# A change to a kernel

A Trainium2 kernel in Tile. Each change is traced through the code before it is run; then its result is given, and at the end why.

## The inputs

From the reference program:

~~~python
kernel_name = 'mk_gnn_resnorm_d1_gnn_r8_36cd62'
_drawn_inputs = setup_inputs
def setup_inputs(seed: int=0):
    np.random.seed(seed)
    _w = jnp.asarray
    def _rec_inputs():
        import jax
        import jax.numpy as jnp
        _gk = jax.random.key(seed)
        x = -0.000202 + 1 * jax.random.normal(jax.random.fold_in(_gk, 1), (12500, 128), jnp.float32)
        _s = jax.random.randint(jax.random.fold_in(_gk, 2), (100000,), 0, 12500, jnp.int32)
        _d = jax.random.randint(jax.random.fold_in(_gk, 3), (100000,), 0, 12500, jnp.int32)
        _loop = jnp.arange(12500, dtype=jnp.int32)
        src = jnp.concatenate([_s, _d, _loop])
        dst = jnp.concatenate([_d, _s, _loop])
        _o = jnp.argsort(dst, stable=True)
        src = src[_o]
        dst = dst[_o]
        edge_attr_128 = -4.21973e-05 + 0.999841 * jax.random.normal(jax.random.fold_in(_gk, 11), (212500, 128), jnp.float32)
        return (x, src, dst, edge_attr_128)
    x, src, dst, edge_attr_128 = _rec_inputs()
    def _L0_gnn_setup():
        import jax, jax.numpy as jnp
        import numpy as np
        NUM_HEADS = 8
        BN_EPS = 1e-05
        ATTN_EPS = 1e-06
        key = jax.random.key(seed)
        N, E, D = (6250, 75000, 128)
        ks = jax.random.split(key, 7)
        s = 1.0 / np.sqrt(D).astype(np.float32)
        return {'x': jax.random.normal(ks[0], (N, D), jnp.float32), 'edge_attr': jax.random.normal(ks[1], (E, D), jnp.float32), 'WQ': jax.random.normal(ks[2], (D, D), jnp.float32) * s, 'WK': jax.random.normal(ks[3], (D, D), jnp.float32) * s, 'WV': jax.random.normal(ks[4], (D, D), jnp.float32) * s, 'WE': jax.random.normal(ks[5], (D, D), jnp.float32) * s, 'bn_gamma': jnp.ones((D,), jnp.float32), 'bn_beta': jnp.zeros((D,), jnp.float32), 'edge_index': jax.random.randint(ks[6], (2, E), 0, N, dtype=jnp.int32)}
    _L0_gnn_all = _L0_gnn_setup()
    _L0_gnn_in = {k: v for k, v in _L0_gnn_all.items() if k in ('WQ', 'WK', 'WV', 'WE', 'bn_gamma', 'bn_beta')}
    del _L0_gnn_all
    return {'x': x, 'src': src, 'dst': dst, 'edge_attr_128': edge_attr_128, 'L0_gnn_WQ': _L0_gnn_in['WQ'], 'L0_gnn_WK': _L0_gnn_in['WK'], 'L0_gnn_WV': _L0_gnn_in['WV'], 'L0_gnn_WE': _L0_gnn_in['WE'], 'L0_gnn_bn_gamma': _L0_gnn_in['bn_gamma'], 'L0_gnn_bn_beta': _L0_gnn_in['bn_beta']}
def setup_inputs(seed=0):
    import zlib
    import numpy as np
    out = dict(_drawn_inputs(seed))
    spreads = {'L0_gnn_bn_gamma': (1.0, 0.2), 'L0_gnn_bn_beta': (0.0, 0.1)}
    factors = {}
    for name, (base, spread) in spreads.items():
        noise = np.random.default_rng([zlib.crc32(name.encode()), seed]).standard_normal(out[name].shape)
        drawn = base * np.exp(spread * noise) if base else spread * noise
        out[name] = jnp.asarray(drawn.astype(out[name].dtype))
    for name, factor in factors.items():
        out[name] = (out[name] * factor).astype(out[name].dtype)
    return out
~~~

## The kernel

This version passes the check below.

~~~python
from contextlib import ExitStack
import concourse.bass as bass
import concourse.tile as tile
from concourse import mybir
from concourse.bass import ds
from concourse._compat import with_exitstack
F32 = mybir.dt.float32
BF16 = mybir.dt.bfloat16
U8 = mybir.dt.uint8
I32 = mybir.dt.int32
AF = mybir.ActivationFunctionType
OP = mybir.AluOpType
AX = mybir.AxisListType
ET = mybir.EngineType
P = 128
H = 8
DH = 16
W = P + H
G = 8
U = 4
WN = 64
CH = 512
NSLOT = 8
NX = 8
EARLY = 4
RUN = 64
FIRST_ROW = 8
ROW_LAG = 3
ROW_STREAMS = (("SP", 16),)
RQ = 4
LAST = [3, 2]
def plan(N, T):
    n, r = divmod(T - sum(LAST), U)
    sizes = [U] * n + [r] * (r > 0) + list(LAST)
    assert n > 1 and len(sizes) % 2 == 0
    starts = [sum(sizes[:g]) for g in range(len(sizes))]
    cuts = list(range(0, N - 64, CH)) + [N - 64, N]
    due = {}
    thr = [0.0] * len(sizes)
    for j, c in enumerate(cuts[1:]):
        need = (c + (64 if c < N - CH else 24)) * T
        g = next((g for g, t in enumerate(starts) if t * N >= need), None)
        if g is not None:
            due.setdefault(g, []).append(j)
            thr[g] = float(c)
    return sizes, starts, cuts, due, thr
def row_plan(sizes):
    full = sizes.count(U) // 2
    used, plan_ = set(), []
    for _, n in ROW_STREAMS:
        groups, end = [], 0
        while True:
            end += P
            g = FIRST_ROW + -(-end // n) - 1 + ROW_LAG
            while g in used:
                g += 1
            if g >= full:
                break
            used.add(g)
            groups.append(g)
        plan_.append(groups)
    return plan_
def row_table(sp, sizes, starts):
    import numpy as np
    out = []
    for (_, n), groups in zip(ROW_STREAMS, row_plan(sizes)):
        ids = np.concatenate([sp[:, starts[2 * g] + G - 1] for g in groups])
        blocks = -(-len(ids) // (P * n))
        pad = np.zeros((blocks * P * n,), np.int32)
        pad[:len(ids)] = ids
        out.append(pad.reshape(blocks, P, n).transpose(1, 0, 2).reshape(P, blocks * n))
    return np.ascontiguousarray(np.concatenate(out, axis=1))
@with_exitstack
def gnn_kernel(
    ctx: ExitStack,
    tc: tile.TileContext,
    x: bass.AP,
    xT: bass.AP,
    src: bass.AP,
    rsrc: bass.AP,
    dst: bass.AP,
    dstb: bass.AP,
    eaT: bass.AP,
    wq: bass.AP,
    wk: bass.AP,
    wv: bass.AP,
    we: bass.AP,
    gamma: bass.AP,
    beta: bass.AP,
    thr: bass.AP,
    out: bass.AP,
    slow_only: bool = False,
):
    nc = tc.nc
    N, D = out.shape
    T = src.shape[1]
    NW = dstb.shape[1]
    usizes, ustarts, cuts, due, _ = plan(N, T)
    NG = NW // 2
    sizes = [usizes[2 * g] + usizes[2 * g + 1] for g in range(NG)]
    starts = [ustarts[2 * g] for g in range(NG)]
    NCH = len(cuts) - 1
    assert D == P and NW == len(usizes)
    ctx.enter_context(tc.manual_schedule())
    consts = ctx.enter_context(tc.tile_pool(name="consts", bufs=1))
    dram = ctx.enter_context(tc.tile_pool(name="dram", bufs=1, space=bass.MemoryType.DRAM))
    rows = ctx.enter_context(tc.tile_pool(name="rows", bufs=1))
    lps = ExitStack()
    pps = ExitStack()
    psp = pps.enter_context(tc.tile_pool(name="psum", bufs=1, space=bass.MemoryType.PSUM))
    wp = lps.enter_context(tc.tile_pool(name="work", bufs=2))
    tps = ExitStack()
    tab = tps.enter_context(tc.tile_pool(name="table", bufs=1))
    late = []
    kvd = dram.tile([N, 2 * P], F32, name="kvd")
    relT = dram.tile([T, P], BF16, name="relT")
    small_ps = psp.tile([P, 4, P], F32, name="ps_m", bufs=1)
    sum_ps = psp.tile([P, 4 * P], F32, name="ps_a", bufs=1)
    iota_ps, spare_ps = small_ps[:, 2, :], sum_ps[:, W:W + P]
    def exp_ps(g):
        c = (g % 2) * G * H
        return small_ps[:, 3, c:c + G * H].rearrange("p (t h) -> p t h", h=H)
    nxg = min(NX, sum(k == G for k in sizes))
    srcs = consts.tile([P, T], I32, name="srcs")
    nc.scalar.dma_start(srcs[:, :nxg * G], src[:, :nxg * G])
    w_kv = consts.tile([P, 2 * P], F32, name="w_kv")
    nc.sync.dma_start(w_kv[:, :P], wk)
    nc.sync.dma_start(w_kv[:, P:], wv)
    hx = consts.tile([P, N + P], F32, name="hx")
    cut = RUN * U
    loaded = [0]
    def load_xT(upto):
        while loaded[0] < min(upto, N):
            c = loaded[0]
            n = min(512 if c < 1024 else 1024, N - c)
            nc.sync.dma_start(hx[:, c:c + n], xT[:, c:c + n])
            loaded[0] += n
    load_xT(1024)
    base_i = consts.tile([P, NW], I32, name="base_i")
    rel_i = consts.tile([P, T], I32, name="rel_i")
    rel = rel_i.bitcast(F32)
    w_q = consts.tile([P, P], F32, name="w_q")
    w_e = consts.tile([P, P], F32, name="w_e")
    gb = consts.tile([P, 2], F32, name="gb")
    def load_rest():
        nc.scalar.dma_start(base_i, bass.AP(tensor=dstb.tensor, offset=dstb.offset, ap=[[0, P], [1, NW]]))
        nc.scalar.dma_start(rel_i[:, :cut], dst[:, :cut])
        nc.scalar.dma_start(row_ids, rsrc)
        nc.scalar.dma_start(w_q, wq)
        nc.scalar.dma_start(w_e, we)
        nc.scalar.dma_start(srcs[:, nxg * G:cut], src[:, nxg * G:cut])
    def load_last():
        nc.scalar.dma_start(rel_i[:, cut:], dst[:, cut:])
        nc.scalar.dma_start(srcs[:, cut:], src[:, cut:])
        nc.scalar.dma_start(gb[:, 0:1], gamma)
        nc.scalar.dma_start(gb[:, 1:2], beta)
    io_i = wp.tile([P, 4, P], I32, name="xt", bufs=2)[:, 0, :]
    nc.gpsimd.iota(io_i, pattern=[[1, P]], base=0, channel_multiplier=0)
    pi_i = consts.tile([P, 1], I32, name="pi_i")
    nc.gpsimd.iota(pi_i, pattern=[[0, 1]], base=0, channel_multiplier=1)
    nc.vector.tensor_copy(iota_ps, io_i)
    piota = consts.tile([P, 1], F32, name="piota")
    nc.vector.tensor_copy(piota, pi_i)
    ident = consts.tile([P, P], F32, name="ident")
    nc.vector.tensor_scalar(ident, iota_ps, piota, None, op0=OP.is_equal)
    wiota = consts.tile([P, 1], F32, name="wiota")
    nc.vector.tensor_copy(wiota[:WN], piota[:WN])
    nc.vector.tensor_scalar(wiota[WN:], piota[WN:], float(-WN), None, op0=OP.add)
    cent = consts.tile([P, P], F32, name="cent")
    nc.vector.tensor_scalar(cent, ident, -1.0 / P, None, op0=OP.add)
    ones = consts.tile([P, 1], F32, name="ones")
    nc.vector.memset(ones, 1.0)
    ones_row = consts.tile([1, P], F32, name="ones_row")
    nc.vector.memset(ones_row, 1.0)
    eps = consts.tile([P, 1], F32, name="eps")
    nc.vector.memset(eps, 1e-5)
    nc.vector.memset(hx[:, N:], 0.0)
    stats = consts.tile([P, NCH, 6], F32, name="stats")
    KV, XG, SLOT, PAIR = {}, {}, {}, {}
    free = list(range(NSLOT))
    pending = list(range(nxg, NG))
    table = [False]
    steady = [False]
    def slot(i):
        return rows.tile([P, 2 * G * P], F32, name=f"slot{i}")
    def kv_view(g, t):
        SLOT[g] = t[0]
        v = t[1].rearrange("p (g d) -> p g d", d=2 * P)
        KV[g] = lambda a, b, c, n=P: (v[:, a:b, c:c + n] if g not in by_row or b < G else
                                      by_row[g][:, :, c:c + n])
    def gather(out, table, e):
        return nc.gpsimd.indirect_dma_start(out=out, out_offset=None, in_=table,
                                            in_offset=bass.IndirectOffsetOnAxis(ap=srcs[:, e:e + 1], axis=0))
    queued = []
    def issue(n=0):
        while len(queued) > n:
            f, *a = queued.pop(0)
            f(*a)
    def pace(step):
        if queued:
            f, *a = queued.pop(0)
            tc.add_manual_dep(f(*a).ins, step.ins.name,
                              mybir.DependencyInfo(mybir.DependencyClass.Sync, mybir.DependencyReason.DATA),
                              reason="pace")
    by_row, fill = {}, {}
    cols = 0
    for (_, n), groups in zip(ROW_STREAMS, row_plan(usizes)):
        tot = len(groups) * P
        for q in range(-(-tot // n)):
            at = (q % P, cols + q // P * n, min(n, tot - q * n))
            fill.setdefault(FIRST_ROW + q, []).append(at + (groups, q * n))
        cols += -(-tot // (P * n)) * n
        by_row.update({g: None for g in groups})
    row_ids = consts.tile([P, cols], I32, name="row_ids")
    kvb = kvd.bitcast(U8).rearrange("n d -> (n d)")
    def parts(g, a, b):
        return [(a, b - 1), (b - 1, b)] if g in by_row and b == G else [(a, b)]
    def fetch_rows(g):
        for p, c, n, groups, at in fill.get(g, []):
            _, offs = nc.values_load_multi_w_load_instructions(
                row_ids[p:p + 1, c:c + n], engines=(ET.SP,), min_val=0, max_val=(N - 1) * 8 * P,
                skip_runtime_bounds_check_because="node ids")
            for r, off in enumerate(offs, at):
                k = groups[r // P]
                if r % P == 0:
                    by_row[k] = late[0].tile([P, 1, 2 * P], F32, name="byrow", bufs=2)
                nc.sync.dma_start(by_row[k][r % P:r % P + 1, 0, :].bitcast(U8), kvb[ds(off, 8 * P)].unsqueeze(0))
    def load_kv():
        while free and pending and table[0]:
            g = pending.pop(0)
            i = free.pop(0)
            kv_view(g, (i, slot(i)))
            for j in range(sizes[g] - (g in by_row)):
                queued.append((gather, KV[g](j, j + 1, 0, 2 * P).rearrange("p a d -> p (a d)"), kvd,
                               starts[g] + j))
            if not steady[0]:
                issue()
    for g in range(nxg):
        if g % 2 == 0:
            PAIR[g // 2] = free.pop(0)
            t = slot(PAIR[g // 2])
        XG[g] = t[:, (g % 2) * G * P:(g % 2 + 1) * G * P].rearrange("p (g d) -> p g d", d=P)
        for j in range(G):
            queued.append((gather, XG[g][:, j, :], x, g * G + j))
    for _ in range(11):
        f, *a = queued.pop(0)
        f(*a)
    turn = [0]
    def evac(o, i, act=None):
        turn[0] += 1
        if act or (act is None and turn[0] % 2):
            return nc.scalar.activation(o, i, AF.Copy)
        return nc.vector.tensor_copy(o, i)
    def wide():
        t = psp.tile([P, 4, P], F32, name=("ps_e", "ps_q")[turn[0] % 2], bufs=2)
        return t.rearrange("p (a b) d -> p a (b d)", b=2)
    def turned():
        return psp.tile([P, 4, P], F32, name="ps_t", bufs=2)
    XT = {}
    def turn_x(g, a, act=None):
        XT[g, a] = wp.tile([P, 4, P], F32, name="xt", bufs=2)
        ps = turned()
        for j in range(4):
            nc.tensor.transpose(ps[:, j, :], XG[g][:, a + j, :], ident)
        evac(XT[g, a], ps, act)
    def project(g, a, ps_kv, act=None):
        for c in (0, 2):
            ps = ps_kv()
            for j in (0, 1):
                nc.tensor.matmul(ps[:, j, :], XT[g, a][:, c + j, :], w_kv, start=True, stop=True)
            evac(KV[g](a + c, a + c + 2, 0, 2 * P), ps, act)
        if a and (g % 2 or g == nxg - 1):
            free.append(PAIR[g // 2])
            load_kv()
    def within(f, g):
        return f(g) if 0 <= g < NG else None
    runs = []
    for w, k in enumerate(usizes):
        if runs and runs[-1][2] == k and runs[-1][1] - runs[-1][0] < RUN:
            runs[-1][1] = w + 1
        else:
            runs.append([w, w + 1, k])
    def vw(a, r):
        return a[:, ustarts[r[0]]:ustarts[r[0]] + (r[1] - r[0]) * r[2]].rearrange("p (g k) -> p g k", k=r[2])
    def bc(a, r):
        return a[:, r[0]:r[1], None].to_broadcast([P, r[1] - r[0], r[2]])
    base_f = consts.tile([P, NW], F32, name="base_f")
    lim = consts.tile([P, NW], F32, name="lim")
    keep = consts.tile([P, NG], F32, name="keep")
    carry = consts.tile([P, NG], F32, name="carry")
    def locate():
        nc.vector.tensor_copy(base_f, base_i)
        nc.vector.tensor_sub(lim[:, :NW - 1], base_f[:, 1:], base_f[:, :NW - 1])
        nc.vector.memset(lim[:, NW - 1:], float(P))
        of = lim.rearrange("p (g h) -> p g h", h=2)
        for h in (0, 1):
            r = slice(h * WN, (h + 1) * WN)
            nc.vector.tensor_scalar(keep[r], of[r, :, h], wiota[r], None, op0=OP.is_gt)
            nc.vector.tensor_scalar(carry[r], of[r, :, h], wiota[r], None, op0=OP.is_equal)
        nc.vector.tensor_scalar(lim, lim, WN - 0.5, None, op0=OP.min)
    def place(r):
        nc.vector.tensor_copy(vw(rel, r), vw(rel_i, r))
        nc.vector.tensor_tensor(vw(rel, r), vw(rel, r), bc(base_f, r), op=OP.subtract)
        end = ustarts[r[0]] + (r[1] - r[0]) * r[2]
        for t in range(ustarts[r[0]], end, P):
            n = min(P, end - t)
            ps = spare_ps
            nc.tensor.transpose(ps[:n], rel[:, t:t + n], ident)
            row = wp.tile([P, P], BF16, name="relrow", bufs=2)
            nc.vector.tensor_copy(row[:n], ps[:n])
            nc.scalar.dma_start(relT[t:t + n, :], row[:n])
    RB = {}
    def load_quad(q):
        t = late[0].tile([P, RQ, U * P], BF16, name="rbq", bufs=2)
        for h in (0, 1):
            at = ustarts[2 * RQ * q + h] * P
            nc.sync.dma_start(t[h * WN:(h + 1) * WN], bass.AP(
                tensor=relT.tensor, offset=relT.offset + at, ap=[[0, WN], [G * P, RQ], [1, U * P]]))
        for k in range(RQ):
            RB[RQ * q + k] = t[:, k, :]
    quads = range(-(-2 * FIRST_ROW // RQ), sizes.count(G) // RQ)
    def load_rel(g):
        if g // RQ in quads:
            return
        RB[g] = wp.tile([P, U * P], BF16, name="rb", bufs=3)
        for h in (0, 1):
            t, n = ustarts[2 * g + h], usizes[2 * g + h]
            nc.sync.dma_start(RB[g][h * WN:(h + 1) * WN, :n * P],
                              bass.AP(tensor=relT.tensor, offset=relT.offset + t * P, ap=[[0, WN], [1, n * P]]))
    mv = consts.tile([P, 2], F32, name="mv")
    ab = consts.tile([P, 2], F32, name="ab")
    def norm_factors():
        nc.vector.bn_aggr(mv, stats)
        nc.scalar.activation(ab[:, 0:1], mv[:, 1:2], AF.Sqrt, bias=eps)
        nc.vector.reciprocal(ab[:, 0:1], ab[:, 0:1])
        nc.vector.tensor_mul(ab[:, 0:1], ab[:, 0:1], gb[:, 0:1])
        nc.vector.tensor_mul(ab[:, 1:2], ab[:, 0:1], mv[:, 0:1])
        nc.vector.tensor_sub(ab[:, 1:2], gb[:, 1:2], ab[:, 1:2])
    warm = consts.tile([P, 1], F32, name="warm")
    bad = consts.tile([P, len(runs) + 1], F32, name="bad")
    bad_i = consts.tile([1, 1], I32, name="bad_i")
    def check(i):
        if i < len(runs):
            tmp = wp.tile([P, 4, P], F32, name="xt", bufs=2).rearrange("p a b -> p (a b)")[:, :RUN * U] \
                .rearrange("p (g k) -> p g k", k=U)
            r = runs[i]
            v = tmp[:, :r[1] - r[0], :r[2]]
            nc.vector.tensor_tensor(v, vw(rel, r), bc(lim, r), op=OP.is_gt)
            nc.vector.scalar_tensor_tensor(v, vw(rel, r), 0.0, v, op0=OP.is_lt, op1=OP.add,
                                           accum_out=bad[:, i:i + 1])
        elif i == len(runs):
            t, thr_s = (wp.tile([P, 4, P], F32, name="xt", bufs=2).rearrange("p a b -> p (a b)")[0:1, :NW]
                        for _ in range(2))
            assert NW <= 4 * P
            nc.sync.dma_start(thr_s, thr)
            nc.vector.memset(bad[:, i:], 0.0)
            nc.vector.tensor_tensor(t, base_f[0:1, :], thr_s, op=OP.is_lt)
            nc.vector.tensor_reduce(bad[0:1, i:], t, axis=AX.X, op=OP.add)
        elif i == len(runs) + 1:
            t = wp.tile([P, 1], F32, name="bad1", bufs=1)
            nc.vector.tensor_reduce(t, bad, axis=AX.X, op=OP.add)
            if slow_only:
                nc.vector.memset(t, 1.0)
            ps = spare_ps
            nc.tensor.matmul(ps[0:1, 0:1], t, ones, start=True, stop=True)
            nc.vector.tensor_copy(bad_i, ps[0:1, 0:1])
    B4 = 4 * P
    NY = -(-N // B4)
    XR = {}
    todo = list(range(NY))
    def width(i):
        return min(B4, N - i * B4)
    def load_x():
        t = slot(free.pop(0))
        for k in range(4):
            if todo:
                i = todo.pop(0)
                XR[i] = t[:, k * B4:(k + 1) * B4]
                nc.sync.dma_start(XR[i][:, :width(i)], xT[:, i * B4:i * B4 + width(i)])
    EA, OH, OT, Q3, XW, BASE, MSG, QE, OS, AT, AGG, WT, PW = ({} for _ in range(13))
    def nt(g):
        return sizes[g]
    def halves(g):
        return [(0, usizes[2 * g]), (usizes[2 * g], nt(g))]
    def load(g):
        n = nt(g)
        EA[g] = wp.tile([P, G, P], F32, name="ea", bufs=3)
        nc.sync.dma_start(EA[g][:, :n, :].rearrange("p a b -> p (a b)"),
                          eaT[:, starts[g] * P:(starts[g] + n) * P])
    def project_main(g):
        half = [tab.tile([P, 4, 2 * P], F32, name="t", bufs=4) for _ in range(2)]
        KV[g] = lambda a, b, c, n=P: half[a // 4][:, a % 4:a % 4 + b - a, c:c + n]
        turn_x(g, 0, True)
        turn_x(g, 4, True)
        yield
        for a in (0, 4):
            project(g, a, lambda: turned().rearrange("p (a b) d -> p a (b d)", b=2), True)
            yield
    def q_window(g):
        _, BASE[g] = nc.values_load_multi_w_load_instructions(
            base_i[0:1, 2 * g:2 * g + 2], engines=(ET.Activation,), min_val=0, max_val=N,
            skip_runtime_bounds_check_because="node ids")
        XW[g] = wp.tile([P, P], F32, name="xw", bufs=8)
        for h in (0, 1):
            nc.scalar.activation(XW[g][:, h * WN:(h + 1) * WN], hx[:, ds(BASE[g][h], WN)], AF.Copy)
    def onehot(g):
        n, m = usizes[2 * g], usizes[2 * g + 1]
        t = wp.tile([P, U * P + U * WN], F32, name="oh", bufs=2)
        one = t[:, :n * P].rearrange("p (a b) -> p a b", b=P)
        two = t[:, U * P:U * P + m * WN].rearrange("p (a b) -> p a b", b=WN)
        OH[g] = [one[:, j, :] for j in range(n)] + [two[:, j, :] for j in range(m)]
        r = rel[:, starts[g]:starts[g] + nt(g)]
        nc.vector.tensor_tensor(one, iota_ps[:, None, :].to_broadcast([P, n, P]),
                                r[:, :n, None].to_broadcast([P, n, P]), op=OP.is_equal)
        nc.vector.tensor_scalar(one[:, :, WN], r[:, :n], lim[:, 2 * g:2 * g + 1], None, op0=OP.is_equal)
        nc.vector.tensor_tensor(two, iota_ps[:, None, :WN].to_broadcast([P, m, WN]),
                                r[:, n:, None].to_broadcast([P, m, WN]), op=OP.is_equal)
    def turned_onehot(g):
        OT[g] = wp.tile([P, U * P], BF16, name="ot", bufs=2)
        if usizes[2 * g] == usizes[2 * g + 1] == U:
            nc.vector.tensor_scalar(OT[g], RB[g], wiota, None, op0=OP.is_equal)
        else:
            for h in (0, 1):
                r, m = slice(h * WN, (h + 1) * WN), usizes[2 * g + h] * P
                nc.vector.tensor_scalar(OT[g][r, :m], RB[g][r, :m], wiota[r], None, op0=OP.is_equal)
    PQ, QR = {}, {}
    def q_mm(g):
        PQ[g] = small_ps[:, 0, :]
        return nc.tensor.matmul(PQ[g], XW[g], w_q, start=True, stop=True)
    def q_hi(g):
        Q3[g] = wp.tile([P, 3, P], BF16, name="q3", bufs=2)
        nc.scalar.activation(Q3[g][:, 0, :], PQ[g], AF.Copy, scale=0.25)
    def q_mid(g):
        QR[g] = wp.tile([P, P], F32, name="qr", bufs=1)
        nc.vector.scalar_tensor_tensor(QR[g], PQ[g], 0.25, Q3[g][:, 0, :], op0=OP.mult, op1=OP.subtract)
        nc.scalar.activation(Q3[g][:, 1, :], QR[g], AF.Copy)
    def q_lo(g):
        nc.vector.tensor_sub(Q3[g][:, 2, :], QR[g], Q3[g][:, 1, :])
    def ehqe(g):
        QE[g], WT[g] = [], []
        for a, b in halves(g):
            eh = psp.tile([P, U * P], F32, name="ps_e", bufs=2)[:, :(b - a) * P]
            nc.tensor.matmul(eh, w_e, EA[g][:, a:b, :].rearrange("p a b -> p (a b)"), start=True, stop=True)
            t = wp.tile([P, U * P], F32, name="wt", bufs=2)
            nc.scalar.activation(t[:, :(b - a) * P], eh, AF.Copy)
            WT[g].append(t)
            QE[g].append(psp.tile([P, U * P], F32, name="ps_q", bufs=2)[:, :(b - a) * P])
        for k in range(3):
            for h, (a, b) in enumerate(halves(g)):
                r = slice(h * WN, (h + 1) * WN)
                nc.tensor.matmul(QE[g][h], Q3[g][r, k, :], OT[g][r, :(b - a) * P], start=(k == 0), stop=(k == 2))
    def both(g, h):
        a, b = halves(g)[h]
        t = WT[g][h][:, :(b - a) * P]
        nc.vector.tensor_tensor(t, t, QE[g][h], op=OP.mult)
    def turn_back(g):
        PW[g] = []
        for h, (a, b) in enumerate(halves(g)):
            ps = turned()
            for j in range(b - a):
                nc.tensor.transpose(ps[:, j, :], WT[g][h][:, j * P:(j + 1) * P], ident)
            PW[g].append(ps)
    PR, SS, RZ = {}, {}, {}
    def products(g):
        PR[g] = wp.tile([P, G, P], F32, name="p", bufs=1)
        for i, (a, b) in enumerate(halves(g)):
            for c, d in parts(g, a, b):
                nc.vector.tensor_tensor(PR[g][:, c:d, :], KV[g](c, d, 0), PW[g][i][:, c - a:d - a, :], op=OP.mult)
    def scores(g):
        n = nt(g)
        SS[g] = wp.tile([P, G, H], F32, name="s", bufs=1)
        nc.vector.tensor_reduce(SS[g][:, :n, :], PR[g][:, :n, :].rearrange("p t (h d) -> p t h d", d=DH),
                                axis=AX.X, op=OP.add)
    def clip_exp(g):
        n = nt(g)
        nc.vector.tensor_scalar(SS[g][:, :n, :], SS[g][:, :n, :], 5.0, -5.0, op0=OP.min, op1=OP.max)
        MSG[g] = wp.tile([P, G, W], F32, name="msg", bufs=2)
        nc.scalar.activation(exp_ps(g)[:, :n, :], SS[g][:, :n, :], AF.Exp)
        nc.scalar.activation(MSG[g][:, :n, P:], SS[g][:, :n, :], AF.Exp)
    def message(g):
        for a, b in (halves(g) if g < nxg and g not in SLOT else parts(g, 0, sizes[g])):
            nc.vector.tensor_tensor(
                MSG[g][:, a:b, :P].rearrange("p t (h d) -> p t h d", d=DH),
                KV[g](a, b, P).rearrange("p t (h d) -> p t h d", d=DH),
                exp_ps(g)[:, a:b, :, None].to_broadcast([P, b - a, H, DH]), op=OP.mult)
        if g in SLOT:
            free.append(SLOT[g])
            load_kv()
    def gather_sum(g):
        AGG[g] = sum_ps[:, :W]
        n = usizes[2 * g]
        for j in [*range(n - 1), *range(n, nt(g)), n - 1]:
            if g and j == n - 1:
                nc.tensor.matmul(AGG[g][0:1, :], carry[WN:, g - 1:g], OS[g - 1][WN:], start=False, stop=False)
            nc.tensor.matmul(AGG[g][WN if j >= n else 0:], OH[g][j], MSG[g][:, j, :], start=(j == 0),
                             stop=(j == n - 1))
    def sums_out(g):
        OS[g] = wp.tile([P, W], F32, name="os", bufs=2)
        nc.scalar.activation(OS[g], AGG[g], AF.Copy)
    def denom(g):
        RZ[g] = wp.tile([P, H], F32, name="rz", bufs=2)
        nc.vector.tensor_scalar(RZ[g], OS[g][:, P:], 1e-6, None, op0=OP.add)
    def recip(g):
        nc.vector.reciprocal(RZ[g], RZ[g])
    def attn(g):
        AT[g] = wp.tile([P, P], F32, name="at", bufs=1)
        nc.vector.scalar_tensor_tensor(
            AT[g].rearrange("p (h d) -> p h d", d=DH), OS[g][:, :P].rearrange("p (h d) -> p h d", d=DH),
            keep[:, g:g + 1], RZ[g][:, :, None].to_broadcast([P, H, DH]), op0=OP.mult, op1=OP.mult)
    NEW = {}
    def add_x(g):
        NEW[g] = ps = (psp.tile([P, 4, P], F32, name="ps_t", bufs=2)[:, 0, :] if NG - 3 <= g < NG - 1 else
                       small_ps[:, 1, :])
        nc.tensor.matmul(ps, AT[g], ident, start=True, stop=False)
        return nc.tensor.matmul(ps, ident, XW[g], start=False, stop=True)
    def x_out(g):
        for h in (0, 1):
            nc.scalar.activation(hx[:, ds(BASE[g][h], WN)], NEW[g][:, h * WN:(h + 1) * WN], AF.Copy)
    def bn_part(j):
        nc.vector.bn_stats(stats[:, j, :], hx[:, cuts[j]:cuts[j + 1]])
    NB = -(-N // P)
    def table_rows(b):
        t = tab.tile([P, 4, 2 * P], F32, name="t", bufs=4)
        for q in range(b, min(b + 4, NB), 2):
            ps = wide()
            m = min(2, NB - q)
            for i in range(m):
                n = min(P, N - (q + i) * P)
                nc.tensor.matmul(ps[:n, i, :], hx[:, (q + i) * P:(q + i) * P + n], w_kv, start=True, stop=True)
            fl = min(m, N // P - q)
            if fl:
                step = evac(t[:, q - b:q - b + fl, :], ps[:, :fl, :])
            if fl < m:
                nc.vector.tensor_copy(t[:n, q - b + fl, :], ps[:n, fl, :])
        full = min(4, N // P - b)
        if full > 0:
            nc.sync.dma_start(kvd[b * P:(b + full) * P, :].rearrange("(c p) d -> p c d", p=P), t[:, :full, :])
        if b + 4 > N // P and N % P:
            r0 = N // P * P
            nc.sync.dma_start(kvd[r0:N, :], t[:N - r0, N // P - b, :])
        while len(queued) > max(0, nxg * G - 11 - 11 * (b // 4 + 1) // 5):
            pace(step)
    NQ = -(-NB // 4)
    early = min(EARLY, nxg)
    piece = {}
    for k in range(2 * early):
        piece.setdefault(3 + k * (NQ - 4) // (2 * early), []).append((k // 2, 4 * (k % 2)))
    def both_halves(g):
        both(g, 0)
        both(g, 1)
    steps = [[(locate,)], [(place, runs[0])], [(q_window, 0), (q_window, 1)], [(q_mm, 0), (q_hi, 0)],
             [(q_mid, 0), (load_rel, 0)], [(q_lo, 0), (load, 0)], [(q_mm, 1), (q_hi, 1), (load_rel, 1)],
             [(q_mid, 1), (q_window, 2)], [(q_lo, 1), (load_rel, 2)], [(load, 1)], [(turned_onehot, 0)],
             [(turned_onehot, 1)], [], [(ehqe, 0), (both_halves, 0)], [(turn_back, 0), (q_mm, 2), (q_hi, 2)],
             [(q_mid, 2)]]
    first_step = NQ - len(steps) - 1
    assert first_step > 3 and max(piece) < first_step + 14
    for q in range(NQ):
        load_xT((q + 5) * 4 * P)
        if q == 2:
            load_rest()
        for g, a in piece.get(q, []):
            if a == 0:
                i = free.pop(0)
                kv_view(g, (i, slot(i)))
            turn_x(g, a)
        table_rows(4 * q)
        for g, a in piece.get(q, []):
            project(g, a, wide)
        k = q - first_step
        if 0 <= k < len(steps):
            for f, *a in steps[k]:
                f(*a)
    while queued:
        f, *a = queued.pop(0)
        f(*a)
    table[0] = True
    load_kv()
    ehqe(1)
    onehot(0)
    within(load, 2)
    turned_onehot(2)
    load_rel(3)
    q_window(3)
    load_rel(4)
    load(3)
    done = set()
    first_check, every = NG // 8, max(1, NG // (2 * len(runs) + 4))
    assert first_check + every * (len(runs) + 1) < NG
    steady[0] = True
    def bn_parts(a, b):
        for w in range(a, b):
            for j in due.get(w, []):
                bn_part(j)
                done.add(j)
    AHEAD = [0, 1, 2, 3, 4, 5, 6, 12, 18]
    RING = ["ps_e", "ps_e", "ps_q", "ps_q", "ps_t", "ps_t", "ps_a", "ps_m"]
    def blocks(i):
        n = width(i)
        return [(k, min(P, n - k * P)) for k in range(-(-n // P))]
    def part_of_x(i, ps):
        for k, m in blocks(i):
            nc.tensor.matmul(ps[:m, k, :], XR[i][:, k * P:k * P + m], cent, start=(k == 0), stop=False)
    PX = {}
    def ahead(i):
        if i in AHEAD:
            r = RING[i % len(RING)]
            PX[i] = psp.tile([P, 4, P], F32, name=r, bufs=RING.count(r))
            part_of_x(i, PX[i])
    for g in range(NG):
        within(load, g + 4)
        within(load_rel, g + 5)
        if (g + 6) % RQ == 0 and (g + 6) // RQ in quads:
            load_quad((g + 6) // RQ)
        fetch_rows(g)
        within(products, g)
        if g == NG - 1:
            ahead(2)
            ahead(3)
        within(both_halves, g + 1)
        step = within(add_x, g - 3)
        step = within(q_mm, g + 3) or step
        if step is not None and queued:
            pace(step)
        issue()
        within(gather_sum, g - 1)
        if g + 1 < nxg and g + 1 not in SLOT:
            for _ in project_main(g + 1):
                pass
        if g == NG - 2:
            ahead(0)
            ahead(1)
        within(turn_back, g + 1)
        within(scores, g)
        within(clip_exp, g)
        within(q_hi, g + 3)
        within(x_out, g - 3)
        within(sums_out, g - 1)
        within(q_lo, g + 2)
        within(denom, g - 2)
        within(recip, g - 2)
        within(attn, g - 2)
        within(q_window, g + 4)
        within(turned_onehot, g + 3)
        within(ehqe, g + 2)
        within(q_mid, g + 3)
        if g == NG - 1:
            add_x(g - 2)
        within(message, g)
        within(onehot, g + 1)
        if g == 2:
            load_last()
        for r in runs[1:]:
            if g == max(4, r[0] // 2 - 12):
                place(r)
        if g >= first_check and (g - first_check) % every == 0:
            check((g - first_check) // every)
        while free and todo and not pending:
            load_x()
        if g == NG - 2:
            flag = [nc.values_load(bad_i[0:1, 0:1], min_val=0, max_val=1 << 20,
                                   skip_runtime_bounds_check_because="a count")]
        bn_parts(2 * g - 5, 2 * g - 3)
        if g == 4:
            nc.vector.tensor_scalar(row_ids, row_ids, 8 * P, None, op0=OP.mult)
        if g == FIRST_ROW - 1:
            tps.close()
            late.append(tps.enter_context(tc.tile_pool(name="late", bufs=1)))
    last = NG - 1
    nc.scalar.activation(warm, eps, AF.Sqrt)
    gather_sum(last)
    x_out(last - 2)
    denom(last - 1)
    recip(last - 1)
    attn(last - 1)
    add_x(last - 1)
    sums_out(last)
    x_out(last - 1)
    denom(last)
    recip(last)
    attn(last)
    bn_parts(2 * last - 3, 2 * last + 1)
    add_x(last)
    for i in (4, 5, 6):
        ahead(i)
    x_out(last)
    for j in range(NCH):
        if j not in done:
            bn_part(j)
    norm_factors()
    tps.close()
    lps.close()
    pairs = [[i] for i in range(min(2, NY))] + [list(range(i, min(i + 2, NY))) for i in range(2, NY - 1, 2)]
    if pairs[-1][-1] < NY - 1:
        pairs.append([NY - 1])
    if len(pairs[-1]) > 1 and width(NY - 1) < B4:
        pairs[-1:] = [[NY - 2], [NY - 1]]
    on_vector = {i for i in range(8, NY, 2) if width(i) == B4 and i not in AHEAD}
    by_reduce = {0, 2} | {i for i in range(3, NY, 2) if width(i) == B4}
    def last_stage(fin, bank, PX):
        Y, PY, V = {}, {}, {}
        pick = fin.tile([P, P], BF16, name="pick", bufs=1)
        nc.gpsimd.memset(pick, 0.0)
        for r in (0, 32, 64):
            nc.gpsimd.memset(pick[r:r + 1], 1.0)
        shift = fin.tile([P, P], BF16, name="shift", bufs=1)
        scaled_cent = fin.tile([P, P], F32, name="scaled_cent", bufs=1)
        def residual(i):
            c, n = i * B4, width(i)
            if i in AHEAD:
                return
            Y[i] = fin.tile([P, B4], F32, name="y", bufs=8)
            y, h = Y[i][:, :n], hx[:, c:c + n]
            if i in on_vector:
                nc.vector.scalar_tensor_tensor(y, h, ab[:, 0:1], XR[i][:, :n], op0=OP.mult, op1=OP.add)
            else:
                nc.gpsimd.tensor_scalar(y, h, ab[:, 0:1], ab[:, 1:2], op0=OP.mult, op1=OP.add)
                nc.gpsimd.tensor_tensor(y, y, XR[i][:, :n], op=OP.add)
        def split_shift():
            ps = bank(7)[:65, 0, :]
            nc.tensor.matmul(ps, ab[:, 1:2].to_broadcast([P, 65]), cent, start=True, stop=True)
            rest = fin.tile([P, P], F32, name="rest", bufs=1)
            mid = fin.tile([P, P], BF16, name="mid", bufs=1)
            nc.scalar.activation(shift[:65], ps, AF.Copy)
            nc.vector.tensor_sub(rest[:65], ps, shift[:65])
            nc.scalar.activation(mid[:65], rest[:65], AF.Copy)
            nc.scalar.activation(shift[32:33], mid[32:33], AF.Copy)
            nc.vector.tensor_sub(shift[64:65], rest[64:65], mid[64:65])
        def centred(i):
            PY[i] = ps = PX[i] if i in PX else bank(i)
            c, full = i * B4, i in AHEAD
            if i == 0:
                split_shift()
            if full:
                if i not in PX:
                    part_of_x(i, ps)
                for k, m in blocks(i):
                    nc.tensor.matmul(ps[:m, k, :], hx[:, c + k * P:c + k * P + m], scaled_cent, start=False,
                                     stop=False)
            if i < 2:
                nc.tensor.matmul(ps, ab[:, 1:2].to_broadcast([P, P]), cent[:, None, :].to_broadcast([P, 4, P]),
                                 start=False, stop=True)
            elif full or i in on_vector:
                nc.tensor.matmul(ps, pick[:65], shift[:65, None, :].to_broadcast([65, 4, P]), start=not full,
                                 stop=full)
            if not full:
                whole = i in on_vector
                for k, m in blocks(i):
                    nc.tensor.matmul(ps[:m, k, :], Y[i][:, k * P:k * P + m], cent, start=not whole,
                                     stop=(k == 3 or not whole))
        def spread(p):
            nb = len(blocks(p[-1]))
            return V[p[0]][:, :len(p), :nb, 0]
        def variance(p):
            v = fin.tile([P, 2, 4, 1], F32, name="v", bufs=4)
            V[p[0]] = v
            if blocks(p[-1])[-1][1] < P:
                nc.vector.memset(v, 1.0)
            for h, i in sorted(enumerate(p), key=lambda e: e[1] not in by_reduce):
                if i in by_reduce:
                    sq4 = fin.tile([P, 4, P], F32, name="sq4", bufs=2)
                    nc.scalar.activation(sq4, PY[i], AF.Square, scale=P ** -0.5)
                    nc.vector.tensor_reduce(v[:, h, :, 0], sq4, axis=AX.X, op=OP.add)
                else:
                    sq = fin.tile([P, P], F32, name="sq")
                    for k, m in blocks(i):
                        nc.scalar.activation(sq[:m], PY[i][:m, k, :], AF.Square, scale=P ** -0.5,
                                             accum_out=v[:m, h, k, :])
            nc.scalar.activation(spread(p), spread(p), AF.Sqrt, bias=eps)
        def scaled(p):
            v = V[p[0]]
            nc.vector.reciprocal(spread(p), spread(p))
            o = fin.tile([P, 2, 4, P], F32, name="o")
            for h, i in enumerate(p):
                bl = blocks(i)
                c, fb = i * B4, sum(m == P for _, m in bl)
                if fb:
                    nc.vector.tensor_tensor(o[:, h, :fb, :], PY[i][:, :fb, :],
                                            v[:, h, :fb, :].to_broadcast([P, fb, P]), op=OP.mult)
                    nc.sync.dma_start(out[c:c + fb * P, :].rearrange("(c p) d -> p c d", p=P), o[:, h, :fb, :])
                for k, m in bl[fb:]:
                    nc.vector.tensor_scalar(o[:m, h, k, :], PY[i][:m, k, :], v[:m, h, k, :], None, op0=OP.mult)
                    nc.sync.dma_start(out[c + k * P:c + k * P + m, :], o[:m, h, k, :])
        nc.vector.tensor_scalar(scaled_cent, cent, ab[:, 0:1], None, op0=OP.mult)
        for i in range(len(pairs) + 5):
            for f, k in ((residual, i), (centred, i - 2), (variance, i - 2), (scaled, i - 3)):
                if 0 <= k < len(pairs):
                    if f in (residual, centred):
                        for c in pairs[k]:
                            f(c)
                    else:
                        f(pairs[k])
    with tc.tile_pool(name="fin", bufs=3) as fin:
        last_stage(fin, lambda i: psp.tile([P, 4, P], F32, name=RING[i % 8], bufs=RING.count(RING[i % 8])), PX)
    pps.close()
    with tc.If(flag[0] != 0):
        any_order(tc, N, T, hx, xT, src, dst, eaT, w_q, w_e, kvd, dram, ident, stats, cuts)
        norm_factors()
        with tc.tile_pool(name="fin", bufs=3) as fin, \
                tc.tile_pool(name="fps", bufs=8, space=bass.MemoryType.PSUM) as fps:
            last_stage(fin, lambda i: fps.tile([P, 4, P], F32, name="ps_y", bufs=8), {})
def any_order(tc, N, T, hx, xT, src, dst, eaT, w_q, w_e, kvd, dram, ident, stats, cuts):
    nc = tc.nc
    NB = -(-N // P)
    qd = dram.tile([NB * P + P, P], F32, name="qd")
    acc = dram.tile([NB * P + P, W], F32, name="acc")
    with tc.tile_pool(name="ao", bufs=1) as ap, \
            tc.tile_pool(name="ao_ps", bufs=1, space=bass.MemoryType.PSUM) as pp:
        nc.sync.dma_start(hx[:, :N], xT)
        zero = ap.tile([P, W], F32, name="zero")
        nc.vector.memset(zero, 0.0)
        for b in range(NB + 1):
            nc.sync.dma_start(acc[b * P:(b + 1) * P, :], zero)
            qs = ap.tile([P, P], F32, name="qs", bufs=2)
            if b < NB:
                n = min(P, N + P - b * P)
                ps = pp.tile([P, P], F32, name="ps_q", bufs=2)
                nc.tensor.matmul(ps[:n], hx[:, b * P:b * P + n], w_q, start=True, stop=True)
                nc.vector.tensor_copy(qs[:n], ps[:n])
            else:
                nc.vector.memset(qs, 0.0)
            nc.sync.dma_start(qd[b * P:(b + 1) * P, :], qs)
        si = ap.tile([P, 1], I32, name="si")
        di = ap.tile([P, 1], I32, name="di")
        df = ap.tile([P, 1], F32, name="df")
        ea = ap.tile([P, P], F32, name="ea1")
        kv = ap.tile([P, 2 * P], F32, name="kv1")
        qe = ap.tile([P, P], F32, name="qe1")
        ac = ap.tile([P, W], F32, name="ac1")
        sel = ap.tile([P, P], F32, name="sel")
        s = ap.tile([P, H], F32, name="s1")
        msg = ap.tile([P, W], F32, name="msg1")
        with tc.For_i(0, T) as t:
            nc.sync.dma_start(si, src[:, ds(t, 1)])
            nc.sync.dma_start(di, dst[:, ds(t, 1)])
            nc.sync.dma_start(ea, eaT[:, ds(t * P, P)])
            nc.gpsimd.indirect_dma_start(out=kv, out_offset=None, in_=kvd,
                                         in_offset=bass.IndirectOffsetOnAxis(ap=si[:, :1], axis=0))
            nc.gpsimd.indirect_dma_start(out=qe, out_offset=None, in_=qd,
                                         in_offset=bass.IndirectOffsetOnAxis(ap=di[:, :1], axis=0))
            nc.gpsimd.indirect_dma_start(out=ac, out_offset=None, in_=acc,
                                         in_offset=bass.IndirectOffsetOnAxis(ap=di[:, :1], axis=0))
            nc.vector.tensor_copy(df, di)
            dt = pp.tile([P, P], F32, name="ps_d")
            nc.tensor.transpose(dt, df.to_broadcast([P, P]), ident)
            nc.vector.tensor_scalar(sel, dt, df, None, op0=OP.is_equal)
            eh = pp.tile([P, P], F32, name="ps_e1")
            nc.tensor.matmul(eh, ea, w_e, start=True, stop=True)
            nc.vector.scalar_tensor_tensor(qe, qe, 0.25, kv[:, :P], op0=OP.mult, op1=OP.mult)
            nc.vector.tensor_tensor(qe, qe, eh, op=OP.mult)
            nc.vector.tensor_reduce(s, qe.rearrange("p (h d) -> p h d", d=DH), axis=AX.X, op=OP.add)
            nc.vector.tensor_scalar(s, s, 5.0, -5.0, op0=OP.min, op1=OP.max)
            nc.scalar.activation(msg[:, P:], s, AF.Exp)
            nc.vector.tensor_tensor(
                msg[:, :P].rearrange("p (h d) -> p h d", d=DH), kv[:, P:].rearrange("p (h d) -> p h d", d=DH),
                msg[:, P:, None].to_broadcast([P, H, DH]), op=OP.mult)
            sm = pp.tile([P, W], F32, name="ps_s")
            nc.tensor.matmul(sm, sel, msg, start=True, stop=True)
            nc.vector.tensor_add(ac, ac, sm)
            nc.gpsimd.indirect_dma_start(out=acc, out_offset=bass.IndirectOffsetOnAxis(ap=di[:, :1], axis=0),
                                         in_=ac, in_offset=None)
        for b in range(NB):
            n = min(P, N - b * P)
            a = ap.tile([P, W], F32, name="a", bufs=2)
            nc.sync.dma_start(a, acc[b * P:(b + 1) * P, :])
            r = ap.tile([P, H], F32, name="r", bufs=2)
            nc.vector.tensor_scalar(r, a[:, P:], 1e-6, None, op0=OP.add)
            nc.vector.reciprocal(r, r)
            at = ap.tile([P, P], F32, name="at1", bufs=2)
            nc.vector.tensor_tensor(
                at.rearrange("p (h d) -> p h d", d=DH), a[:, :P].rearrange("p (h d) -> p h d", d=DH),
                r[:, :, None].to_broadcast([P, H, DH]), op=OP.mult)
            ps = pp.tile([P, P], F32, name="ps_q", bufs=2)
            nc.tensor.transpose(ps, at, ident)
            nc.vector.tensor_add(hx[:, b * P:b * P + n], hx[:, b * P:b * P + n], ps[:, :n])
        for j in range(len(cuts) - 1):
            nc.vector.bn_stats(stats[:, j, :], hx[:, cuts[j]:cuts[j + 1]])
def lay_out(x, src, dst, edge_attr_128, L0_gnn_WQ, L0_gnn_WK, L0_gnn_WV, L0_gnn_WE, L0_gnn_bn_gamma,
            L0_gnn_bn_beta):
    import numpy as np
    x, src, dst, ea = (np.asarray(a) for a in (x, src, dst, edge_attr_128))
    N, E = x.shape[0], src.shape[0]
    T = -(-E // P)
    sizes, starts, _, _, thr = plan(N, T)
    def tiles(a, fill):
        p = np.full((T * P,), fill, np.int32)
        p[:E] = a
        return np.ascontiguousarray(p.reshape(T, P).T)
    sp = tiles(src, 0)
    eaT = np.zeros((P, T * P), np.float32)
    eaT[:, :E] = ea.T
    return {
        "x": np.ascontiguousarray(x),
        "xT": np.ascontiguousarray(x.T),
        "src": sp,
        "rsrc": row_table(sp, sizes, starts),
        "dst": tiles(dst, N),
        "dstb": np.ascontiguousarray(dst[None, [t * P for t in starts]]),
        "eaT": eaT,
        "wq": np.asarray(L0_gnn_WQ), "wk": np.asarray(L0_gnn_WK),
        "wv": np.asarray(L0_gnn_WV), "we": np.asarray(L0_gnn_WE),
        "gamma": np.asarray(L0_gnn_bn_gamma).reshape(P, 1),
        "beta": np.asarray(L0_gnn_bn_beta).reshape(P, 1),
        "thr": np.asarray([thr], np.float32),
    }
def kernel(**inputs):
    import numpy as np
    import concourse.bacc as bacc
    from concourse.bass_utils import run_bass_kernel_spmd
    N = np.asarray(inputs["x"]).shape[0]
    arrays = lay_out(**inputs)
    nc = bacc.Bacc("TRN2", target_bir_lowering=False, num_devices=1)
    args = [nc.dram_tensor(k, a.shape, mybir.dt.from_np(a.dtype), kind="ExternalInput").ap()
            for k, a in arrays.items()]
    args.append(nc.dram_tensor("out", (N, P), F32, kind="ExternalOutput").ap())
    with tile.TileContext(nc) as tc:
        gnn_kernel(tc, *args)
    r = run_bass_kernel_spmd(nc, [arrays], core_ids=[0])
    return r.results[0]["out"]
~~~

## The check

Each version is built for the chip and then run in the instruction-level simulator with its race detector on. The run must end, and the outputs must be finite and agree with the reference within bounds. A version can fail by a data race, a semaphore race, a deadlock, NaN or inf, wrong values, a read of memory that it has not written, or a refusal by the build. The simulator fills memory that was never written with NaN and refuses most reads of bytes that still belong to an earlier tile. Tile gives a tile its slot at its first write; tiles of one tag take their slots in the order in which the code first writes them, while other ready work may be reordered; a deadlock over slots is found when the kernel is built. The race detector takes semaphore waits and drains, with what follows from them, as order. Queue order serves between TensorE's matmuls and transposes, except in the row-tile case below; on another engine it does not order a compute instruction's write after an earlier compute instruction's read, whatever the distance. It also counts as data races, when nothing orders them, two engines on one PSUM bank and 32-partition quadrant, reads included; two matmuls from different row tiles of one tiling mode into one bank and quadrant; and two Pool instructions in which different Q7 cores both read or both write the same 16 partitions, the cores being counted from each operand's start partition. A wait on an engine's compute instruction covers its earlier compute instructions. Most reads of SBUF or PSUM bytes last written under another tensor's name are refused, padding included.

## Change 1, to the kernel above

~~~diff
--- before.py
+++ after.py
@@ -24,6 +24,7 @@
 NX = 8
 EARLY = 4
 RUN = 64
+ROWS = P
 FIRST_ROW = 8
 ROW_LAG = 3
 ROW_STREAMS = (("SP", 16),)
@@ -60,16 +61,8 @@
             groups.append(g)
         plan_.append(groups)
     return plan_
-def row_table(sp, sizes, starts):
-    import numpy as np
-    out = []
-    for (_, n), groups in zip(ROW_STREAMS, row_plan(sizes)):
-        ids = np.concatenate([sp[:, starts[2 * g] + G - 1] for g in groups])
-        blocks = -(-len(ids) // (P * n))
-        pad = np.zeros((blocks * P * n,), np.int32)
-        pad[:len(ids)] = ids
-        out.append(pad.reshape(blocks, P, n).transpose(1, 0, 2).reshape(P, blocks * n))
-    return np.ascontiguousarray(np.concatenate(out, axis=1))
+def row_groups(sizes):
+    return [2 * g for groups in row_plan(sizes) for g in groups]
 @with_exitstack
 def gnn_kernel(
     ctx: ExitStack,
@@ -145,7 +138,9 @@
     def load_rest():
         nc.scalar.dma_start(base_i, bass.AP(tensor=dstb.tensor, offset=dstb.offset, ap=[[0, P], [1, NW]]))
         nc.scalar.dma_start(rel_i[:, :cut], dst[:, :cut])
-        nc.scalar.dma_start(row_ids, rsrc)
+        for q, m, c, n, at in row_loads:
+            nc.scalar.dma_start(row_ids[q % P:q % P + m, c:c + n], bass.AP(
+                tensor=rsrc.tensor, offset=rsrc.offset + at, ap=[[n, m], [1, n]]))
         nc.scalar.dma_start(w_q, wq)
         nc.scalar.dma_start(w_e, we)
         nc.scalar.dma_start(srcs[:, nxg * G:cut], src[:, nxg * G:cut])
@@ -203,13 +198,20 @@
                               mybir.DependencyInfo(mybir.DependencyClass.Sync, mybir.DependencyReason.DATA),
                               reason="pace")
     by_row, fill = {}, {}
-    cols = 0
+    row_loads = []
+    cols = ids = 0
     for (_, n), groups in zip(ROW_STREAMS, row_plan(usizes)):
         tot = len(groups) * P
         for q in range(-(-tot // n)):
             at = (q % P, cols + q // P * n, min(n, tot - q * n))
             fill.setdefault(FIRST_ROW + q, []).append(at + (groups, q * n))
+        for q in range(0, tot // n, P):
+            row_loads.append((q, min(P, tot // n - q), cols + q // P * n, n, ids + q * n))
+        if tot % n:
+            q = tot // n
+            row_loads.append((q, 1, cols + q // P * n, tot % n, ids + q * n))
         cols += -(-tot // (P * n)) * n
+        ids += tot
         by_row.update({g: None for g in groups})
     row_ids = consts.tile([P, cols], I32, name="row_ids")
     kvb = kvd.bitcast(U8).rearrange("n d -> (n d)")
@@ -887,13 +889,14 @@
         p[:E] = a
         return np.ascontiguousarray(p.reshape(T, P).T)
     sp = tiles(src, 0)
+    rsrc = [sp[:, starts[g] + G - 1].reshape(P // ROWS, ROWS) for g in row_groups(sizes)]
     eaT = np.zeros((P, T * P), np.float32)
     eaT[:, :E] = ea.T
     return {
         "x": np.ascontiguousarray(x),
         "xT": np.ascontiguousarray(x.T),
         "src": sp,
-        "rsrc": row_table(sp, sizes, starts),
+        "rsrc": np.ascontiguousarray(np.concatenate(rsrc, axis=1)),
         "dst": tiles(dst, N),
         "dstb": np.ascontiguousarray(dst[None, [t * P for t in starts]]),
         "eaT": eaT,
~~~

### Trace

1. The diff, hunk by hunk.
- Hunk 1 adds `ROWS = P`, used only in `lay_out`.
- Hunk 2 replaces the host function `row_table`, which built a zero-padded [P, blocks·n] table, with `row_groups`, which returns unit indices `2 * g`.
- Hunk 3 replaces the one DMA `row_ids <- rsrc` in `load_rest` with a loop of ScalarE-queue DMAs into slices of `row_ids` (pool `consts`, I32).
- Hunk 4 builds `row_loads` and the running offset `ids`. `cols` and the shape of `row_ids` keep their formula.
- Hunks 5 and 6 make `rsrc` a flat [1, groups·128] array with no padding.
No PSUM bank, pool tag or SBUF size changes.

2. The plan in numbers. E = 212500, so T = ceil(212500/128) = 1661 (1660·128 = 212480). `divmod(T - sum(LAST), U)` = divmod(1656, 4) = (414, 0). `sizes` is 414 fours, then 3 and 2: 416 entries, which is even, as the assert wants. NG = 208 and `full = 414 // 2` = 207.

3. `row_plan` with n = 16. On trip k, `end` = 128k and g = 8 + 8k − 1 + 3 = 10 + 8k. Trip 1 gives 18, trip 2 gives 26, trip 12 gives 106, trip 24 gives 202. Trip 25 gives 210 ≥ 207 and breaks. There are 24 groups, so `tot` = 24·128 = 3072.

4. The host array. Is the flat order that of the old `ids`? The old code took `sp[:, starts[2 * g] + G - 1]`. The new code takes `starts[g]` with g already doubled by `row_groups`, the same column. Each column is reshaped to (1, 128) and concatenated along axis 1, giving [1, 3072] with element 128·k + r equal to row r of group k. The order matches, and the dtype stays int32, so the DMA into `row_ids` involves no cast and is legal on the ScalarE queue.

5. `row_loads`. `tot // n` = 192, so `range(0, 192, P)` gives q = 0 and q = 128.
- q = 0: (0, min(128, 192) = 128, column 0, 16, offset 0).
- q = 128: (128, min(128, 64) = 64, column 128 // 128 · 16 = 16, 16, offset 2048).
`tot % n` = 0, so the tail branch adds nothing. `cols` = ceil(3072/2048)·16 = 32, so `row_ids` is [128, 32].

6. The two DMAs. The first writes `row_ids[0:128, 0:16]` from `ap=[[16, 128], [1, 16]]` at offset 0, elements 0 to 2047. The second has `q % P` = 0 and writes `row_ids[0:64, 16:32]` from `ap=[[16, 64], [1, 16]]` at offset 2048, with last element 2048 + 63·16 + 15 = 3071. The source holds 3072 elements, so both reads are in bounds. The destinations are disjoint column ranges, with partitions on dim 0 and a contiguous last dim. The block `row_ids[64:128, 16:32]`, 64 partitions × 64 bytes, is named by neither DMA.

7. What the old code put there. `row_table` allocated `pad = np.zeros((blocks * P * n,))` with blocks = 2, or 4096 ids, of which the last 1024 were zeros. After the transpose these landed at block 1, partitions 64 to 127. The old `dma_start(row_ids, rsrc)` therefore wrote all 128 × 32 elements. That removed write was the only writer of the block: the listing has no memset or other write to `row_ids` before its first read.

8. Is `row_loads` defined in time? `load_rest` is a closure called at `if q == 2` in the table loop, after `row_loads` and `row_ids` are both bound. Its loop variables are local to it and leave the caller's `q` alone. The neighbours on the ScalarE queue are loads into `rel_i` and `w_q`, other tiles, and no hand-written wait went with the removed line, since Tile derives the waits from tile accesses.

9. The reader `fetch_rows`. It loads `row_ids[p:p + 1, c:c + n]` for `fill` entry q at (q % 128, q // 128 · 16). Entry q = 0, at g = 8, reads partition 0, columns 0 to 15, ids 0 to 15. Entry q = 127 reads partition 127, ids 2032 to 2047. Entry q = 128 reads partition 0, columns 16 to 31, ids 2048 to 2063. The last, q = 191 at g = 199, reads partition 63, columns 16 to 31, ids 3056 to 3071. Each lies inside a region of step 6 with the right ids, so this reader alone would be served correctly.

10. The other reader. The main loop holds
`if g == 4: nc.vector.tensor_scalar(row_ids, row_ids, 8 * P, None, op0=OP.mult)`.
Does it touch the hole? Its input is the whole tile, 128 partitions by 32 columns, including partitions 64 to 127, columns 16 to 31. The line is unchanged by the diff, is outside any `tc.If`, and g = 4 is reached since NG = 208. Tile makes it wait for both new DMAs, but neither writes those bytes, so no schedule fills them. The VectorE instruction reads 1024 int32 elements never written under the name `row_ids`.

11. What the check makes of that read. It lists a read of memory that the kernel has not written as a failure, and refuses most reads of bytes last written under another tensor's name, padding included. If the addresses held an earlier tile, the refusal is direct. If they are fresh they hold the NaN fill; the operand is I32, so the fill is read as an integer pattern, and how the simulator converts it is not printed. The products go back only into the hole, which step 9 shows is never fetched, so no NaN or wrong value has a path to `out`. The read itself is the fault.

12. Remaining places. Races: the two DMAs are disjoint, the multiply at g = 4 follows both by read-after-write on the tile, and the SP register loads from g = 8 follow the multiply. Space: unchanged in SBUF, and one extra DMA. `any_order` does not use `rsrc` or `row_ids`.

13. Weighing. The build has no new ground to refuse, the values fetched are those of the passing version, and no race or deadlock was found. One fault is certain on every schedule: the whole-tile multiply at g = 4 reads `row_ids[64:128, 16:32]`, which lost its writer with the padding. The version would pass only if the simulator tolerates an integer read of fresh fill whose result is unused; a NaN report is the lesser alternative. The forecast is a failure by a read of unwritten memory.

Verdict before the run: it reads memory that it has not written, or goes out of bounds (chance of passing: 14 in 100).

### Result

The version read memory that it had not written, or went out of bounds.

~~~text
RuntimeError: Attempt to read data for sbuf tensor row_ids_113 (id: 24) accessed memory that's partially uninitialized
~~~

## Trying a fix

Step 10 found this fault: `row_ids_113` is `row_ids`, partially uninitialized because neither load writes `row_ids[64:128, 16:32]`, which the multiply at `g == 4` reads. The repair must confine that multiply to the regions in `row_loads`; this keeps the unpadded `rsrc`.

~~~diff
--- before.py
+++ after.py
@@ -665,5 +665,7 @@
         bn_parts(2 * g - 5, 2 * g - 3)
         if g == 4:
-            nc.vector.tensor_scalar(row_ids, row_ids, 8 * P, None, op0=OP.mult)
+            for q, m, c, n, at in row_loads:
+                ids_in = row_ids[q % P:q % P + m, c:c + n]
+                nc.vector.tensor_scalar(ids_in, ids_in, 8 * P, None, op0=OP.mult)
         if g == FIRST_ROW - 1:
             tps.close()
~~~

The two multiplies cover `row_ids[0:128, 0:16]` and `row_ids[0:64, 16:32]`, exactly the written regions, once each. All 192 reads of `fetch_rows` lie inside them, from g = 8 on. Both start at partition 0 and are disjoint, so they add no race or space. The loop names replace no value read later. The remaining risk is a fault in the two loads or in the register loads that the first message hid, which looks small. Chance of passing: 94 in 100.

The patched version passed the check.

The run confirms that the unwritten read is gone and that no second fault lay behind it in this check; the patched version was not run on a chip. The patch cures the fault: the hole is neither written nor read. It keeps the unpadded `rsrc` and gives up only the single multiply, now two. The try's "must" is too strong: by the code, scaling the ids by 8 * P in `lay_out` and dropping the multiply would also serve, as would a memset of `row_ids` ahead of the loads.

## Why change 1 failed

The rule comes from the check and its message: for most reads, this multiply's among them, every byte that the instruction reads must have been written, whether or not the result is used. Before the change, the zeros of `pad` gave every element a writer. By the code, the products of the hole are never fetched and cannot reach `out`, so only the checker is shown to object; no chip run was made.

The trace in hindsight. Step 10 decided it, with the hole that step 6 measured and the lost writer that step 7 traced to `pad`. One detail is false: step 1 speaks of hunks 5 and 6, but the diff has five hunks, and both `rsrc` edits in `lay_out` stand in the fifth; nothing rests on it. The result settles the doubt of steps 11 and 13: the simulator refuses an I32 read of partly unwritten bytes even when the result goes unused, and it reports that read, not a NaN. Step 11 stated openly that the handling of the fill was not printed. The trace named no second fault, and the patched version passes.

To carry over. When a change replaces a whole-tile load from a padded host array by exact-size partial loads, list every reader of the tile, in-place whole-tile operations included, and compare each reader's extent with the union of all writes to the tile that are ordered before it.
